# A change to a kernel

A Trainium2 kernel in raw Bass. Each change is traced through the code before it is run; then its result is given, and at the end why.

## The inputs

From the reference program:

~~~python
kernel_name = 'mk_conv_seq_d1_conv_nchw512_be1c3b'
_drawn_inputs = setup_inputs
def setup_inputs(seed: int = 0):
    np.random.seed(seed)
    _w = jnp.asarray
    def _rec_inputs():
        import jax
        import jax.numpy as jnp
        _gk = jax.random.key(seed)
        x = 7.22e-05 + 1 * jax.random.normal(jax.random.fold_in(_gk, 1), (16, 512, 32, 32), jnp.float32)
        return x
    x = _rec_inputs()
    def _L0_conv_setup():
        import jax, jax.numpy as jnp
        import numpy as np
        EPS_W = 0.0001
        EPS_PIX = 1e-08
        B_CONTRIB = 0.3
        def normalize_weight(w, eps=EPS_W):
            O = w.shape[0]
            fan_in = w.size // O
            wf = w.reshape(O, fan_in)
            n = jnp.linalg.norm(wf, axis=1, keepdims=True)
            alpha = np.float32(np.sqrt(1.0 / fan_in, dtype=np.float32))
            return (wf / (eps + alpha * n)).reshape(w.shape)
        def pixnorm(x, eps=EPS_PIX):
            return x / jnp.sqrt(jnp.mean(x * x, axis=-1, keepdims=True) + eps)
        key = jax.random.key(seed)
        k1, k2, k3 = jax.random.split(key, 3)
        B, C, H, W = (16, 512, 32, 32)
        x = jax.random.normal(k1, (B, C, H, W), dtype=jnp.float32)
        w_proj = jax.random.normal(k2, (3 * C, C, 1, 1), dtype=jnp.float32)
        w_out = jax.random.normal(k3, (C, C, 1, 1), dtype=jnp.float32)
        return {'x': x, 'w_proj': w_proj, 'w_out': w_out}
    _L0_conv_all = _L0_conv_setup()
    _L0_conv_in = {k: v for k, v in _L0_conv_all.items() if k in ('w_proj', 'w_out', )}
    del _L0_conv_all
    return {
        "x": x,
        "L0_conv_w_proj": _L0_conv_in["w_proj"],
        "L0_conv_w_out": _L0_conv_in["w_out"],
    }
def setup_inputs(seed=0):
    import zlib
    import numpy as np
    out = dict(_drawn_inputs(seed))
    spreads = {}
    factors = {}
    for name, (base, spread) in spreads.items():
        noise = np.random.default_rng([zlib.crc32(name.encode()), seed]).standard_normal(out[name].shape)
        drawn = base * np.exp(spread * noise) if base else spread * noise
        out[name] = jnp.asarray(drawn.astype(out[name].dtype))
    for name, factor in factors.items():
        out[name] = (out[name] * factor).astype(out[name].dtype)
    return out
~~~

## The kernel

This version passes the check below. Lines that stand in the diff are not repeated here, as marked.

~~~python
from contextlib import ExitStack
from math import sqrt
import numpy as np
import concourse.bass as bass
from concourse import mybir
F32 = mybir.dt.float32
F32R = mybir.dt.float32r
F16 = mybir.dt.float16
I32 = mybir.dt.int32
ACT = mybir.ActivationFunctionType
ALU = mybir.AluOpType
AX = mybir.AxisListType
P = 128
B, C, H, W = 16, 512, 32, 32
N = H * W
D = 64
HEADS = C // D
PAIRS = HEADS // 2
O3 = 3 * C
CT = C // P
NT = N // P
NH = 512
PAIR_O = 6 * D
EPS_W = 1e-4
EPS_PIX = 1e-8
B_CONTRIB = 0.3
A_C, B_C = np.float32(1.0 - B_CONTRIB), np.float32(B_CONTRIB)
DIV = float(np.sqrt(A_C * A_C + B_C * B_C, dtype=np.float32))
FAN_IN = float(np.sqrt(C, dtype=np.float32))
ALPHA = float(np.sqrt(1.0 / C, dtype=np.float32))
QK_SCALE = 1.0 / sqrt(sqrt(D))
QK_UP = 2.0 ** 10
V_UP = 2.0 ** 12
WO_UP = 2.0 ** 14
# ... lines 35 to 56 stand in the diff
    wp_in = w_proj.rearrange("(m p) c a b -> p m (c a b)", p=P)
    wo_in = w_out.rearrange("(m p) c a b -> p m (c a b)", p=P)
    WP_TILES, WO_TILES = O3 // P, C // P
    W_TILES = WP_TILES + WO_TILES
    W_GROUPS = W_TILES // 4
    with ExitStack() as ctx:
        def sb(name, shape, dt):
            return ctx.enter_context(nc.sbuf_tensor(name, shape, dt))
        def pb(name, shape, dt):
            return ctx.enter_context(nc.psum_tensor(name, shape, dt))
        def sem(name):
            return ctx.enter_context(nc.semaphore(name))
        wpT_hi = sb("wpT_hi", [P, CT, O3], F32R)
# ... lines 70 to 82 stand in the diff
        rs_unit = sb("rs_unit", [P, NT, 6], F32)
        qk_pair = sb("qk_pair", [P, NT, 2, 5 * D], F16)
        qkT = sb("qkT", [P, 2, 3, N], F16)
        VCOLS = 2 * D + 1
        v_pair = sb("v_pair", [P, 4, NT, VCOLS + 1], F16)
        e_tile = sb("e_tile", [P, 2, 2, NH], F32)
        probs = sb("probs", [P, 2, 2, NT, NH], F16)
# ... lines 90 to 102 stand in the diff
        ps_score = pb("ps_score", [P, 2, 2, NH], F32)
        ps_pv = pb("ps_pv", [P, 2, NH], F32)
        ps_proj = pb("ps_proj", [P, NH], F32)
        ps_aux = pb("ps_aux", [P, NH], F32)
        ps_aux16 = ps_aux[:, :].bitcast(F16)
        w_loaded = [sem(f"w_loaded{g}") for g in range(W_GROUPS)]
        ident_made = sem("ident_made")
        consts_set = sem("consts_set")
        w_squared = sem("w_squared")
        w_step = sem("w_step")
        w_scaled = sem("w_scaled")
        w_turned = sem("w_turned")
        w_high = sem("w_high")
        w_low = sem("w_low")
        x_loaded = [sem(f"x_loaded{i}") for i in range(2)]
        x_high = sem("x_high")
        x_split = sem("x_split")
        proj_done = sem("proj_done")
        squared = sem("squared")
        proj_copied = sem("proj_copied")
        reduced = sem("reduced")
        norm_step = sem("norm_step")
        scaled = sem("scaled")
        qk_high = sem("qk_high")
        v_high = sem("v_high")
        qk_low = sem("qk_low")
        v_low = sem("v_low")
        qk_turned = sem("qk_turned")
        qkT_copied = sem("qkT_copied")
# ... lines 132 to 137 stand in the diff
        pv_inverted = sem("pv_inverted")
        pv_added = sem("pv_added")
        res_scaled = sem("res_scaled")
        res_high = sem("res_high")
        res_low = sem("res_low")
        res_turned = sem("res_turned")
        resT_copied = sem("resT_copied")
        out_done = sem("out_done")
        x_res_loaded = [sem(f"x_res_loaded{i}") for i in range(2)]
        out_added = sem("out_added")
        out_scaled = sem("out_scaled")
        out_stored = [sem(f"out_stored{i}") for i in range(2)]
        def after(eng, semaphore, count):
            if isinstance(count, int) and count <= 0:
# ... lines 152 to 165 stand in the diff
                body(b)
            body(B - 1, nxt=False)
            body(B, cur=False, nxt=False)
# ... lines 169 to 179 stand in the diff
            def load_x(b, piece):
                n = 8 * b + piece
                after(sp, x_split, n - 1)
                sp.dma_start(x_raw[:, piece % 2, :],
                             x_in[bass.ds(b, 1), piece // 2, :, (piece % 2) * NH:(piece % 2 + 1) * NH]
                             .rearrange("a p n -> p (a n)")).then_inc(x_loaded[piece % 2], 16)
            def load_residual(b, k):
                after(sp, out_stored[k % 2], 16 * (4 * b + k // 2))
                sp.dma_start(x_res[:, k % 2, :],
                             x_in[bass.ds(b, 1), k // 2, :, (k % 2) * NH:(k % 2 + 1) * NH]
                             .rearrange("a p n -> p (a n)")).then_inc(x_res_loaded[k % 2], 16)
            def store(b, k):
                sp.wait_ge(out_scaled, 8 * b + k + 1)
                sp.dma_start(out_v[bass.ds(b, 1), k // 2, :, (k % 2) * NH:(k % 2 + 1) * NH]
                             .rearrange("a p n -> p (a n)"),
# ... lines 195 to 209 stand in the diff
                sp.dma_start(w_raw[:, 4 * g:4 * g + 4, :], src).then_inc(w_loaded[g], 16)
            timeline(sp, task)
            for i in range(2):
                sp.wait_ge(out_stored[i], 16 * 4 * B)
        @block.scalar
        def _(act):
            def square(b, n):
                act.wait_ge(proj_done, 32 * b + n + 1)
# ... lines 218 to 238 stand in the diff
                after(act, scores_done, 8 * (8 * b + h - 1))
                act.activation(qkT[:, h % 2, a, :], ps_aux16, ACT.Copy).then_inc(qkT_copied, 1)
            def exp(b, t):
                act.wait_ge(scores_done, SLOTS * b + t + 1)
# ... lines 243 to 248 stand in the diff
                act.activation(pv_low[:, t % 2, :], ps_pv[:, t % 2, D + 1:VCOLS], ACT.Copy) \
                    .then_inc(pv_low_copied, 1)
            def finish(b, k):
                act.wait_ge(out_added, 8 * b + k + 1)
# ... lines 253 to 275 stand in the diff
                    act.wait_ge(w_squared, m)
                act.activation(w_scratch, w_raw[:, m, :], ACT.Square,
                               accum_out=w_sumsq[:, m:m + 1]).then_inc(w_squared, 1)
            for m in range(W_TILES):
                act.wait_ge(w_turned, m + 1)
                turned = ps_score[:, m % 2, 0, :].rearrange("p (t o) -> p t o", o=P)
                if m < WP_TILES:
                    act.activation(wpT_hi[:, :, m * P:(m + 1) * P], turned, ACT.Copy).then_inc(w_high, 1)
                else:
                    o = (m - WP_TILES) * P
                    act.activation(woT_hi[:, :, o:o + P], turned, ACT.Copy, scale=WO_UP).then_inc(w_high, 1)
            act.wait_ge(consts_set, 4)
# ... lines 288 to 313 stand in the diff
            def reduce(b, n):
                dve.wait_ge(squared, 32 * b + n + 1)
                if n % NT == 0:
                    after(dve, norm_step, (RSQRT_STEPS + 2) * (4 * b + n // NT))
# ... lines 318 to 359 stand in the diff
            def add_low(b, t):
                it = t % 4
                if it == 0:
                    after(dve, res_low, 16 * b + t // 4)
                dve.wait_ge(pv_low_copied, SLOTS * b + t + 1)
                dve.reciprocal(inv_sum[:, it:it + 1], ps_pv[:, t % 2, D:D + 1]).then_inc(pv_inverted, 1)
                dve.tensor_tensor(pv_sum[:, it, :], ps_pv[:, t % 2, 0:D], pv_low[:, t % 2, :],
                                  ALU.add).then_inc(pv_added, 1)
            def split_res(b, u):
                h, half = u // 2, u % 2
                cols = slice((h % 2) * D, (h % 2 + 1) * D)
# ... lines 371 to 391 stand in the diff
                dve.scalar_tensor_tensor(out=x_res[:, k % 2, :], in0=ps_aux[:, :],
                                         scalar=float(B_C) / float(A_C) / (V_UP * WO_UP),
# ... lines 394 to 428 stand in the diff
            dve.memset(unit[:, :, 0:2], sqrt(D) * QK_SCALE * QK_UP).then_inc(consts_set, 1)
            dve.memset(unit[:, :, 2:3], sqrt(D) * V_UP).then_inc(consts_set, 1)
            dve.wait_ge(consts_set, 4)
# ... lines 432 to 439 stand in the diff
            dve.wait_ge(w_step, n + 2)
            dve.tensor_scalar(w_rs[:, :], w_rs[:, :], FAN_IN, None, ALU.mult).then_inc(w_step, 1)
            dve.wait_ge(w_step, n + 3)
            dve.reciprocal(w_rs[:, :], w_rs[:, :]).then_inc(w_step, 1)
            dve.wait_ge(w_step, n + 4)
            for m in range(W_TILES):
                dve.tensor_scalar(w_raw[:, m, :], w_raw[:, m, :], w_rs[:, m:m + 1], None,
                                  ALU.mult).then_inc(w_scaled, 1)
            for m in range(W_TILES):
                dve.wait_ge(w_high, m + 1)
                turned = ps_score[:, m % 2, 0, :].rearrange("p (t o) -> p t o", o=P)
                if m < WP_TILES:
                    cols = slice(m * P, (m + 1) * P)
                    dve.tensor_tensor(wpT_lo[:, :, cols], turned, wpT_hi[:, :, cols].bitcast(F32),
                                      ALU.subtract).then_inc(w_low, 1)
                else:
                    cols = slice((m - WP_TILES) * P, (m - WP_TILES + 1) * P)
                    dve.scalar_tensor_tensor(out=woT_lo[:, :, cols], in0=turned, scalar=WO_UP,
                                             in1=woT_hi[:, :, cols], op0=ALU.mult,
                                             op1=ALU.subtract).then_inc(w_low, 1)
            dve.wait_ge(w_turned, W_TILES)
# ... lines 461 to 486 stand in the diff
                    pe.wait_ge(copied, per * (b + e) + count)
            def turn_qk(b, m, s):
# ... lines 489 to 496 stand in the diff
                                      qk_pair[:, nt, h % 2, first:first + 2 * D], ident16[:, :])
                mm.then_inc(qk_turned, 1)
            def score(b, t):
                h, half, k = t // HEAD_SLOTS, t // UNIT_SLOTS % 2, t % UNIT_SLOTS
                if t % HEAD_SLOTS == 0:
                    pe.wait_ge(qkT_copied, 3 * (8 * b + h + 1))
                after(pe, exp_done, SLOTS * b + t - 1)
                q = qkT[:, h % 2, 0, half * NH:(half + 1) * NH]
                for jj in range(2):
                    keys = slice((2 * k + jj) * P, (2 * k + jj + 1) * P)
                    pe.matmul(ps_score[:, t % 2, jj, :], qkT[:, h % 2, 1, keys], q, start=True, stop=False)
                    mm = pe.matmul(ps_score[:, t % 2, jj, :], qkT[:, h % 2, 2, keys], q,
                                   start=False, stop=True)
                mm.then_inc(scores_done, 1)
            def attend(b, t):
                u, it = t // 4, t % 4
# ... lines 513 to 520 stand in the diff
                    parts = [(0, VCOLS), (1, D + 1)]
                    if jt == NT - 1:
                        parts.reverse()
                    for part, cols in parts:
                        mm = pe.matmul(ps_pv[:, t % 2, 0:cols], probs[:, u % 2, part, jt, queries],
                                       v_pair[:, h % 4, jt, 0:cols], start=(jt == 0 and part == 0),
                                       stop=(jt == NT - 1 and part == 0))
                mm.then_inc(pv_done, 1)
            def turn_res(b, m, s):
                p, part = m // 2, m % 2
# ... lines 531 to 576 stand in the diff
            pe.wait_ge(consts_set, 4)
            timeline(pe, task)
_INS = {"x": "x", "L0_conv_w_proj": "w_proj", "L0_conv_w_out": "w_out"}
def kernel(**inputs):
    import concourse.bacc as _bacc
    from concourse.bass_utils import run_bass_kernel_spmd as _run
    nc = _bacc.Bacc("TRN2", target_bir_lowering=False, num_devices=1)
    arrays, args = {}, []
    for name, short in _INS.items():
        a = np.ascontiguousarray(inputs[name])
        arrays[f"in_{short}"] = a
        args.append(nc.dram_tensor(f"in_{short}", a.shape, mybir.dt.from_np(a.dtype),
                                   kind="ExternalInput").ap())
    args.append(nc.dram_tensor("out_0", (B, C, H, W), F32, kind="ExternalOutput").ap())
    prepare_and_attend(nc, *args)
    r = _run(nc, [arrays], core_ids=[0])
    return r.results[0]["out_0"]
~~~

## The check

Each version is built for the chip and then run in the instruction-level simulator with its race detector on. The run must end, and the outputs must be finite and agree with the reference within bounds. A version can fail by a data race, a semaphore race, a deadlock, NaN or inf, wrong values, a read of memory that it has not written, or a refusal by the build. The simulator fills memory that was never written with NaN and refuses most reads of bytes that still belong to an earlier tile.

## Change 1, to the kernel above

~~~diff
--- before.py
+++ after.py
@@ -35,22 +35,36 @@
 PROB_SHIFT = 3.0
 RSQRT_SEED = 1597463007.0
 SLOTS = 64
+TICKS = 4
 UNIT_SLOTS = 4
 HEAD_SLOTS = 8
 PAIR_SLOTS = 16
-PROJ_AT = [PAIR_SLOTS * p - 24 + o for p in range(PAIRS) for o in (0, 1, 3, 4, 6, 7, 9, 10)]
-NORM_AT = [PAIR_SLOTS * p - 13 for p in range(PAIRS)]
-SCALE_AT = [PAIR_SLOTS * p - 12 + hh for p in range(PAIRS) for hh in range(2)]
-HIGH_AT = [PAIR_SLOTS * p - 11 + hh for p in range(PAIRS) for hh in range(2)]
-LOW_AT = [PAIR_SLOTS * p - 10 + hh for p in range(PAIRS) for hh in range(2)]
-TURN_QK_AT = [PAIR_SLOTS * p + o for p in range(PAIRS) for o in (-7, -5, -3, 1, 3, 5)]
+def ticks(*offsets):
+    return [round(TICKS * (PAIR_SLOTS * p + o)) for p in range(PAIRS) for o in offsets]
+SCORE, EXP, HIGH_P, LOW_P = 1, 2, 3, 3
 PV_LAG = 5
-RES_AT = [UNIT_SLOTS * u + PV_LAG + 3 for u in range(2 * HEADS)]
-TURN_RES_AT = [PAIR_SLOTS * p + 23 + o for p in range(PAIRS) for o in range(2)]
-OUT_AT = [SLOTS + o for o in (10, 12, 14, 15, 16, 18, 20, 22)]
-SPLIT_AT = [-29, -29, -28, -28, -27, -27, -26, -26]
-FIRST_SLOT = -32
-LAST_SLOT = SLOTS + 26
+ATTEND, COPY_LOW, ADD_LOW = 0, 1, 2
+ACT_HIGH = (3,)
+PROJ_STEP = 0.75
+PROJ_AT = ticks(*[-24 + 0.5 + PROJ_STEP * i for i in range(2 * NT)])
+PROJ_COPY_AT = [at + 2 for at in PROJ_AT[1::2]]
+REDUCE_AT = [at + 5 for at in PROJ_AT[1::2]]
+NORM_AT = ticks(-11.75, -11.25, -10.75)
+SCALE_AT = ticks(-10.25, -9.75, -7.5, -6.75)
+HIGH_AT = ticks(-9.5, -9, -6.25, -5.75)
+LOW_AT = ticks(-8.75, -8.25, -7.75, -5.5, -5, -4.5)
+TURN_QK_AT = ticks(-4, -3, -2, 0.5, 2, 3.5)
+COPY_QKT_AT = [at + 1 for at in TURN_QK_AT]
+SPLIT_RES_AT = [TICKS * (UNIT_SLOTS * u + PV_LAG + 3) + 3 for u in range(2 * HEADS)]
+TURN_RES_AT = [round(TICKS * o) for o in (27.25, 28, 39, 40, 55, 56, 70, 71)]
+COPY_RES_AT = [at + 1 for at in TURN_RES_AT]
+OUT_AT = [round(TICKS * (SLOTS + o)) for k in (8.5, 10.5, 15, 19.5, 21, 22.5, 24, 25.5) for o in (k, k + 0.5)]
+ADD_OUT_AT = [at + 3 for at in OUT_AT[1::2]]
+FINISH_AT = [at + 4 for at in ADD_OUT_AT]
+SPLIT_AT = [round(TICKS * o) for o in (-29, -28.5, -28, -27.5, -27, -26.5, -26, -25.5)]
+X_HIGH_AT = [at - 2 for at in SPLIT_AT]
+FIRST_TICK = -33 * TICKS
+LAST_TICK = (SLOTS + 30) * TICKS
 def prepare_and_attend(nc, x, w_proj, w_out, out):
     x_in = x.rearrange("b (t p) h w -> b t p (h w)", p=P)
     out_v = out.rearrange("b (t p) h w -> b t p (h w)", p=P)
@@ -70,13 +84,13 @@
         wpT_lo = sb("wpT_lo", [P, CT, O3], F32R)
         woT_hi = sb("woT_hi", [P, CT, C], F16)
         woT_lo = sb("woT_lo", [P, CT, C], F16)
-        ident32 = sb("ident32", [P, P], F32)
         ident16 = sb("ident16", [P, P], F16)
         x_raw = sb("x_raw", [P, 2, NH], F32)
         x_hi = sb("x_hi", [P, CT, N], F32R)
         x_lo = sb("x_lo", [P, CT, N], F32R)
         proj = sb("proj", [P, NT, PAIR_O], F32)
         squares = sb("squares", [P, 2, PAIR_O], F32)
+        ident32 = squares[:, 0, 0:P]
         sumsq = sb("sumsq", [P, NT, 6], F32)
         rs = sb("rs", [P, NT, 6], F32)
         rs_t = sb("rs_t", [P, NT, 6], F32)
@@ -90,13 +104,13 @@
         pv_low = sb("pv_low", [P, 2, D], F32)
         pv_sum = sb("pv_sum", [P, 4, D], F32)
         inv_sum = sb("inv_sum", [P, 4], F32)
-        res_pair = sb("res_pair", [P, 2, NT, 2 * D], F16)
+        res_pair = sb("res_pair", [P, 2, 2, NT, 2 * D], F16)
         resT = sb("resT", [P, 2, CT, N], F16)
         x_res = sb("x_res", [P, 2, NH], F32)
         shift = sb("shift", [P, 1], F32)
         w_sumsq = sb("w_sumsq", [P, W_TILES], F32)
         w_rs = sb("w_rs", [P, W_TILES], F32)
-        w_rs_t = sb("w_rs_t", [P, W_TILES], F32)
+        w_rs_t = e_tile[:, 1, 0, 0:W_TILES]
         w_raw = probs[:, :, :, :, :].rearrange("p a b j n -> p (a b j n)").bitcast(F32) \
             .rearrange("p (m c) -> p m c", c=C)
         w_scratch = e_tile[:, 0, 0, :]
@@ -132,6 +146,7 @@
         scores_done = sem("scores_done")
         exp_done = sem("exp_done")
         probs_high = sem("probs_high")
+        probs_high_act = sem("probs_high_act")
         probs_low = sem("probs_low")
         pv_done = sem("pv_done")
         pv_low_copied = sem("pv_low_copied")
@@ -152,14 +167,15 @@
                 return
             eng.wait_ge(semaphore, count)
         def timeline(eng, task):
+            span = SLOTS * TICKS
             def body(b, prev=True, cur=True, nxt=True):
-                for s in range(SLOTS):
-                    if prev and s + SLOTS <= LAST_SLOT:
-                        task(b - 1, s + SLOTS)
+                for s in range(span):
+                    if prev and s + span <= LAST_TICK:
+                        task(b - 1, s + span)
                     if cur:
                         task(b, s)
-                    if nxt and s - SLOTS >= FIRST_SLOT:
-                        task(b + 1, s - SLOTS)
+                    if nxt and s - span >= FIRST_TICK:
+                        task(b + 1, s - span)
             body(-1, prev=False, cur=False)
             body(0, prev=False)
             with eng.Fori(1, B - 1) as b:
@@ -169,11 +185,11 @@
         block = ctx.enter_context(nc.Block())
         @block.gpsimd
         def _(pool):
-            pool.memset(ident32[:, :], 0.0).then_inc(ident_made, 1)
+            pool.memset(ident32, 0.0).then_inc(ident_made, 1)
             pool.memset(ident16[:, :], 0.0).then_inc(ident_made, 1)
             pool.wait_ge(ident_made, 2)
-            for t in (ident32, ident16):
-                pool.affine_select(out=t[:, :], in_=t[:, :], compare_op=ALU.not_equal, fill=1.0, base=0,
+            for t in (ident32, ident16[:, :]):
+                pool.affine_select(out=t, in_=t, compare_op=ALU.not_equal, fill=1.0, base=0,
                                    pattern=[[-1, P]], channel_multiplier=1).then_inc(ident_made, 1)
         @block.sync
         def _(sp):
@@ -195,15 +211,15 @@
                              x_res[:, k % 2, :]).then_inc(out_stored[k % 2], 16)
             def task(b, s):
                 for piece, at in enumerate(SPLIT_AT):
-                    if at - 2 == s:
+                    if at - 2 * TICKS == s:
                         load_x(b, piece)
-                if s == OUT_AT[0] - 2:
+                if s == OUT_AT[0] - 4 * TICKS:
                     load_residual(b, 0)
                     load_residual(b, 1)
-                for k, at in enumerate(OUT_AT):
+                for k, at in enumerate(FINISH_AT):
                     if at + 1 == s:
                         store(b, k)
-                        if k + 2 < len(OUT_AT):
+                        if k + 2 < len(FINISH_AT):
                             load_residual(b, k + 2)
             for g in range(W_GROUPS):
                 src = wp_in[:, 4 * g:4 * g + 4, :] if 4 * g < WP_TILES else wo_in
@@ -218,21 +234,29 @@
                 after(act, reduced, 32 * b + n - 1)
                 act.activation(squares[:, n % 2, :], ps_proj[:, 0:PAIR_O], ACT.Square).then_inc(squared, 1)
             def copy_proj(b, n):
-                if n % NT == 0:
-                    after(act, qk_low, 8 * b + 2 * (n // NT))
-                    after(act, v_low, 8 * b + 2 * (n // NT))
+                if n % (NT // 2) == 0:
+                    done = 8 * b + n // (NT // 2) - 1
+                    after(act, qk_low, 2 * done)
+                    after(act, v_low, done)
                 act.activation(proj[:, n % NT, :], ps_proj[:, 0:PAIR_O], ACT.Copy).then_inc(proj_copied, 1)
-            def high(b, h):
-                hh = h % 2
-                act.wait_ge(scaled, 8 * b + h + 1)
-                after(act, qk_turned, 3 * (8 * b + h - 1))
-                src = proj[:, :, hh * 3 * D:(hh + 1) * 3 * D].rearrange("p n (g d) -> p n g d", d=D)
-                act.activation(qk_pair[:, :, hh, 0:D], src[:, :, 0, :], ACT.Copy).then_inc(qk_high, 1)
-                k_twice = qk_pair[:, :, hh, D:5 * D].rearrange("p n (e g d) -> p n e g d", g=2, d=D)
-                act.activation(k_twice[:, :, :, 1, :], src[:, :, 1:2, :].broadcast_to([P, NT, 2, D]),
-                               ACT.Copy).then_inc(qk_high, 1)
-                after(act, pv_done, 8 * (8 * b + h - 3))
-                act.activation(v_pair[:, h % 4, :, 0:D], src[:, :, 2, :], ACT.Copy).then_inc(v_high, 1)
+            def high(b, j, part):
+                p, tiles = j // 2, slice((j % 2) * NT // 2, (j % 2 + 1) * NT // 2)
+                src = proj[:, tiles, :].rearrange("p n (h g d) -> p n h g d", g=3, d=D)
+                dst = qk_pair[:, tiles, :, :]
+                if part == 0:
+                    act.wait_ge(scaled, 2 * (8 * b + j + 1))
+                    after(act, qk_turned, 6 * (4 * b + p))
+                    act.activation(dst[:, :, :, 0:D], src[:, :, :, 0, :], ACT.Copy).then_inc(qk_high, 1)
+                    after(act, pv_done, PAIR_SLOTS * (4 * b + p - 1))
+                    heads = slice(2 * (p % 2), 2 * (p % 2) + 2)
+                    act.activation(v_pair[:, heads, tiles, 0:D].rearrange("p h n d -> p n h d"),
+                                   src[:, :, :, 2, :], ACT.Copy).then_inc(v_high, 1)
+                else:
+                    for hh in range(2):
+                        twice = dst[:, :, hh, D:5 * D].rearrange("p n (e g d) -> p n e g d", g=2, d=D)
+                        act.activation(twice[:, :, :, 1, :],
+                                       src[:, :, hh, 1:2, :].broadcast_to([P, NT // 2, 2, D]),
+                                       ACT.Copy).then_inc(qk_high, 1)
             def copy_qkT(b, m):
                 h, a = m // 3, m % 3
                 act.wait_ge(qk_turned, 24 * b + m + 1)
@@ -243,6 +267,21 @@
                 after(act, probs_low, SLOTS * b + t - 1)
                 act.activation(e_tile[:, t % 2, :, :], ps_score[:, t % 2, :, :], ACT.Exp,
                                bias=shift[:, 0:1], scale=1.0 / (QK_UP * QK_UP)).then_inc(exp_done, 1)
+            def high_probs(b, t):
+                u, k = t // UNIT_SLOTS, t % UNIT_SLOTS
+                after(act, pv_done, UNIT_SLOTS * (16 * b + u - 1))
+                act.wait_ge(exp_done, SLOTS * b + t + 1)
+                act.activation(probs[:, u % 2, 0, 2 * k:2 * k + 2, :], e_tile[:, t % 2, :, :],
+                               ACT.Copy).then_inc(probs_high_act, 1)
+            def high_x(b, piece):
+                ct, half = piece // 2, slice((piece % 2) * NH, (piece % 2 + 1) * NH)
+                act.wait_ge(x_loaded[piece % 2], 16 * (4 * b + piece // 2 + 1))
+                after(act, proj_done, 32 * b)
+                act.activation(x_hi[:, ct, half], x_raw[:, piece % 2, :], ACT.Copy).then_inc(x_high, 1)
+            def copy_resT(b, m):
+                act.wait_ge(res_turned, 8 * b + m + 1)
+                after(act, out_done, 8 * b)
+                act.activation(resT[:, m % 2, m // 2, :], ps_aux16, ACT.Copy).then_inc(resT_copied, 1)
             def copy_low(b, t):
                 act.wait_ge(pv_done, SLOTS * b + t + 1)
                 after(act, pv_added, SLOTS * b + t - 1)
@@ -253,23 +292,32 @@
                 act.activation(x_res[:, k % 2, :], x_res[:, k % 2, :], ACT.Copy,
                                scale=float(A_C) / DIV).then_inc(out_scaled, 1)
             def task(b, s):
-                if 0 <= s - PV_LAG < SLOTS:
-                    copy_low(b, s - PV_LAG)
-                if 0 <= s < SLOTS:
-                    exp(b, s)
-                for n, at in enumerate(PROJ_AT):
+                slot, tick = divmod(s, TICKS)
+                if 0 <= slot - PV_LAG < SLOTS and tick == COPY_LOW:
+                    copy_low(b, slot - PV_LAG)
+                if 0 <= slot < SLOTS and tick == EXP:
+                    exp(b, slot)
+                if 0 <= slot < SLOTS and tick == HIGH_P and slot % UNIT_SLOTS in ACT_HIGH:
+                    high_probs(b, slot)
+                for n, at in enumerate(PROJ_COPY_AT):
                     if at == s:
                         square(b, n)
                         copy_proj(b, n)
-                for h, at in enumerate(HIGH_AT):
-                    if at == s:
-                        high(b, h)
-                for m, at in enumerate(TURN_QK_AT):
+                for j, at in enumerate(HIGH_AT):
+                    if at == s:
+                        high(b, j // 2, j % 2)
+                for m, at in enumerate(COPY_QKT_AT):
                     if at == s:
                         copy_qkT(b, m)
-                for k, at in enumerate(OUT_AT):
-                    if at + 1 == s:
+                for m, at in enumerate(COPY_RES_AT):
+                    if at == s:
+                        copy_resT(b, m)
+                for k, at in enumerate(FINISH_AT):
+                    if at == s:
                         finish(b, k)
+                for piece, at in enumerate(X_HIGH_AT):
+                    if at == s:
+                        high_x(b, piece)
             for m in range(W_TILES):
                 act.wait_ge(w_loaded[m // 4], 16)
                 if m:
@@ -288,26 +336,23 @@
             timeline(act, task)
         @block.vector
         def _(dve):
-            def rsqrt(y, a, t, step, done):
+            def rsqrt_seed(y, a, step):
                 dve.tensor_scalar(y.bitcast(I32), a.bitcast(I32), -0.5, RSQRT_SEED, ALU.mult, ALU.add) \
                    .then_inc(step, 1)
-                for i in range(4):
+            def rsqrt_newton(y, a, t, step, done, first, end):
+                for i in range(first, end):
+                    dve.wait_ge(step, done + 3 * i)
+                    dve.tensor_tensor(t, y, y, ALU.mult).then_inc(step, 1)
                     dve.wait_ge(step, done + 3 * i + 1)
-                    dve.tensor_tensor(t, y, y, ALU.mult).then_inc(step, 1)
-                    dve.wait_ge(step, done + 3 * i + 2)
                     dve.scalar_tensor_tensor(out=t, in0=t, scalar=-0.5, in1=a, op0=ALU.mult,
                                              op1=ALU.mult).then_inc(step, 1)
-                    dve.wait_ge(step, done + 3 * i + 3)
+                    dve.wait_ge(step, done + 3 * i + 2)
                     dve.scalar_tensor_tensor(out=y, in0=t, scalar=1.5, in1=y, op0=ALU.add,
                                              op1=ALU.mult).then_inc(step, 1)
-                dve.wait_ge(step, done + 13)
             RSQRT_STEPS = 13
             def split_x(b, piece):
                 n = 8 * b + piece
                 ct, half = piece // 2, slice((piece % 2) * NH, (piece % 2 + 1) * NH)
-                dve.wait_ge(x_loaded[piece % 2], 16 * (4 * b + piece // 2 + 1))
-                after(dve, proj_done, 32 * b)
-                dve.tensor_copy(x_hi[:, ct, half], x_raw[:, piece % 2, :]).then_inc(x_high, 1)
                 dve.wait_ge(x_high, n + 1)
                 dve.tensor_tensor(x_lo[:, ct, half], x_raw[:, piece % 2, :],
                                   x_hi[:, ct, half].bitcast(F32), ALU.subtract).then_inc(x_split, 1)
@@ -318,42 +363,57 @@
                 dve.tensor_reduce(sumsq[:, n % NT, :],
                                   squares[:, n % 2, :].rearrange("p (g d) -> p g d", d=D), AX.X,
                                   ALU.add).then_inc(reduced, 1)
-            def norms(b, p):
-                dve.wait_ge(reduced, 32 * b + NT * (p + 1))
-                after(dve, scaled, 8 * b + 2 * p)
+            def norms(b, p, part):
                 done = (RSQRT_STEPS + 2) * (4 * b + p)
-                dve.tensor_scalar(sumsq[:, :, :], sumsq[:, :, :], D * EPS_PIX, None, ALU.add) \
-                   .then_inc(norm_step, 1)
-                dve.wait_ge(norm_step, done + 1)
-                rsqrt(rs[:, :, :], sumsq[:, :, :], rs_t[:, :, :], norm_step, done + 1)
-                dve.tensor_tensor(rs[:, :, :], rs[:, :, :], rs_unit[:, :, :], ALU.mult).then_inc(norm_step, 1)
-            def scale(b, h):
-                p, hh = h // 2, h % 2
+                if part == 0:
+                    dve.wait_ge(reduced, 32 * b + NT * (p + 1))
+                    after(dve, scaled, 4 * (4 * b + p))
+                    dve.tensor_scalar(sumsq[:, :, :], sumsq[:, :, :], D * EPS_PIX, None, ALU.add) \
+                       .then_inc(norm_step, 1)
+                    dve.wait_ge(norm_step, done + 1)
+                    rsqrt_seed(rs[:, :, :], sumsq[:, :, :], norm_step)
+                    rsqrt_newton(rs[:, :, :], sumsq[:, :, :], rs_t[:, :, :], norm_step, done + 2, 0, 1)
+                elif part == 1:
+                    rsqrt_newton(rs[:, :, :], sumsq[:, :, :], rs_t[:, :, :], norm_step, done + 2, 1, 3)
+                else:
+                    rsqrt_newton(rs[:, :, :], sumsq[:, :, :], rs_t[:, :, :], norm_step, done + 2, 3, 4)
+                    dve.wait_ge(norm_step, done + RSQRT_STEPS + 1)
+                    dve.tensor_tensor(rs[:, :, :], rs[:, :, :], rs_unit[:, :, :], ALU.mult) \
+                       .then_inc(norm_step, 1)
+            def scale(b, j):
+                p, tiles = j // 4, slice(2 * (j % 4), 2 * (j % 4) + 2)
                 dve.wait_ge(proj_copied, 32 * b + NT * (p + 1))
                 dve.wait_ge(norm_step, (RSQRT_STEPS + 2) * (4 * b + p + 1))
-                v = proj[:, :, hh * 3 * D:(hh + 1) * 3 * D].rearrange("p n (g d) -> p n g d", d=D)
-                r = rs[:, :, hh * 3:(hh + 1) * 3].unsqueeze(3).broadcast_to([P, NT, 3, D])
+                v = proj[:, tiles, :].rearrange("p n (g d) -> p n g d", d=D)
+                r = rs[:, tiles, :].unsqueeze(3).broadcast_to([P, 2, 6, D])
                 dve.tensor_tensor(v, v, r, ALU.mult).then_inc(scaled, 1)
-            def low(b, h):
-                hh = h % 2
-                src = proj[:, :, hh * 3 * D:(hh + 1) * 3 * D].rearrange("p n (g d) -> p n g d", d=D)
-                dst = qk_pair[:, :, hh, 0:4 * D].rearrange("p n (g e d) -> p n g e d", e=2, d=D)
-                dve.wait_ge(qk_high, 2 * (8 * b + h + 1))
-                dve.tensor_tensor(dst[:, :, :, 1, :], src[:, :, 0:2, :], dst[:, :, :, 0, :],
-                                  ALU.subtract).then_inc(qk_low, 1)
-                dve.wait_ge(v_high, 8 * b + h + 1)
-                dve.tensor_tensor(v_pair[:, h % 4, :, D + 1:VCOLS], src[:, :, 2, :],
-                                  v_pair[:, h % 4, :, 0:D], ALU.subtract).then_inc(v_low, 1)
+            def low(b, j, part):
+                p, tiles = j // 2, slice((j % 2) * NT // 2, (j % 2 + 1) * NT // 2)
+                src = proj[:, tiles, :].rearrange("p n (h g d) -> p n h g d", g=3, d=D)
+                if part < 2:
+                    dst = qk_pair[:, tiles, part, 0:4 * D].rearrange("p n (g e d) -> p n g e d", e=2, d=D)
+                    dve.wait_ge(qk_high, 3 * (8 * b + j + 1))
+                    dve.tensor_tensor(dst[:, :, :, 1, :], src[:, :, part, 0:2, :], dst[:, :, :, 0, :],
+                                      ALU.subtract).then_inc(qk_low, 1)
+                else:
+                    heads = slice(2 * (p % 2), 2 * (p % 2) + 2)
+                    dve.wait_ge(v_high, 8 * b + j + 1)
+                    v = v_pair[:, heads, tiles, :].rearrange("p h n d -> p n h d")
+                    dve.tensor_tensor(v[:, :, :, D + 1:VCOLS], src[:, :, :, 2, :], v[:, :, :, 0:D],
+                                      ALU.subtract).then_inc(v_low, 1)
+            dve_high = [k for k in range(UNIT_SLOTS) if k not in ACT_HIGH]
             def split_probs_high(b, t):
                 u, k = t // UNIT_SLOTS, t % UNIT_SLOTS
                 dve.wait_ge(exp_done, SLOTS * b + t + 1)
-                if k == 0:
-                    after(dve, pv_done, UNIT_SLOTS * (16 * b + u - 1))
+                after(dve, pv_done, UNIT_SLOTS * (16 * b + u - 1))
                 dve.tensor_copy(probs[:, u % 2, 0, 2 * k:2 * k + 2, :], e_tile[:, t % 2, :, :]) \
                    .then_inc(probs_high, 1)
             def split_probs_low(b, t):
                 u, k = t // UNIT_SLOTS, t % UNIT_SLOTS
-                dve.wait_ge(probs_high, SLOTS * b + t + 1)
+                if k in ACT_HIGH:
+                    dve.wait_ge(probs_high_act, len(ACT_HIGH) * (16 * b + u) + ACT_HIGH.index(k) + 1)
+                else:
+                    dve.wait_ge(probs_high, len(dve_high) * (16 * b + u) + dve_high.index(k) + 1)
                 dve.tensor_tensor(probs[:, u % 2, 1, 2 * k:2 * k + 2, :], e_tile[:, t % 2, :, :],
                                   probs[:, u % 2, 0, 2 * k:2 * k + 2, :], ALU.subtract) \
                    .then_inc(probs_low, 1)
@@ -371,21 +431,17 @@
                 dve.wait_ge(pv_added, 4 * (16 * b + u + 1))
                 dve.wait_ge(pv_inverted, 4 * (16 * b + u + 1))
                 if u % 4 == 0:
-                    after(dve, res_turned, 2 * (4 * b + u // 4))
+                    after(dve, res_turned, 2 * (4 * b + u // 4 - 1))
                 dve.tensor_tensor(pv_sum[:, :, :], pv_sum[:, :, :],
                                   inv_sum[:, :].unsqueeze(2).broadcast_to([P, 4, D]),
                                   ALU.mult).then_inc(res_scaled, 1)
                 dve.wait_ge(res_scaled, 16 * b + u + 1)
-                dve.tensor_copy(res_pair[:, 0, 4 * half:4 * half + 4, cols], pv_sum[:, :, :]) \
+                dve.tensor_copy(res_pair[:, u // 4 % 2, 0, 4 * half:4 * half + 4, cols], pv_sum[:, :, :]) \
                    .then_inc(res_high, 1)
                 dve.wait_ge(res_high, 16 * b + u + 1)
-                dve.tensor_tensor(res_pair[:, 1, 4 * half:4 * half + 4, cols], pv_sum[:, :, :],
-                                  res_pair[:, 0, 4 * half:4 * half + 4, cols],
+                dve.tensor_tensor(res_pair[:, u // 4 % 2, 1, 4 * half:4 * half + 4, cols], pv_sum[:, :, :],
+                                  res_pair[:, u // 4 % 2, 0, 4 * half:4 * half + 4, cols],
                                   ALU.subtract).then_inc(res_low, 1)
-            def copy_resT(b, m):
-                dve.wait_ge(res_turned, 8 * b + m + 1)
-                after(dve, out_done, 8 * b)
-                dve.tensor_copy(resT[:, m % 2, m // 2, :], ps_aux16).then_inc(resT_copied, 1)
             def add_out(b, k):
                 dve.wait_ge(out_done, 8 * b + k + 1)
                 dve.wait_ge(x_res_loaded[k % 2], 16 * (4 * b + k // 2 + 1))
@@ -394,35 +450,34 @@
                                          in1=x_res[:, k % 2, :], op0=ALU.mult,
                                          op1=ALU.add).then_inc(out_added, 1)
             def task(b, s):
-                if 0 <= s - PV_LAG < SLOTS:
-                    add_low(b, s - PV_LAG)
-                if 0 <= s < SLOTS:
-                    split_probs_high(b, s)
-                    split_probs_low(b, s)
-                for n, at in enumerate(PROJ_AT):
+                slot, tick = divmod(s, TICKS)
+                for n, at in enumerate(REDUCE_AT):
                     if at == s:
                         reduce(b, n)
-                for p, at in enumerate(NORM_AT):
-                    if at == s:
-                        norms(b, p)
-                for h, at in enumerate(SCALE_AT):
-                    if at == s:
-                        scale(b, h)
-                for h, at in enumerate(LOW_AT):
-                    if at == s:
-                        low(b, h)
-                for u, at in enumerate(RES_AT):
-                    if at == s:
-                        split_res(b, u)
-                for m, at in enumerate(TURN_RES_AT):
-                    if at == s:
-                        copy_resT(b, m)
-                for k, at in enumerate(OUT_AT):
+                for j, at in enumerate(NORM_AT):
+                    if at == s:
+                        norms(b, j // 3, j % 3)
+                for j, at in enumerate(SCALE_AT):
+                    if at == s:
+                        scale(b, j)
+                for j, at in enumerate(LOW_AT):
+                    if at == s:
+                        low(b, j // 3, j % 3)
+                for k, at in enumerate(ADD_OUT_AT):
                     if at == s:
                         add_out(b, k)
                 for piece, at in enumerate(SPLIT_AT):
                     if at == s:
                         split_x(b, piece)
+                if 0 <= slot - PV_LAG < SLOTS and tick == ADD_LOW:
+                    add_low(b, slot - PV_LAG)
+                for u, at in enumerate(SPLIT_RES_AT):
+                    if at == s:
+                        split_res(b, u)
+                if 0 <= slot < SLOTS and tick == HIGH_P and slot % UNIT_SLOTS not in ACT_HIGH:
+                    split_probs_high(b, slot)
+                if 0 <= slot < SLOTS and tick == LOW_P:
+                    split_probs_low(b, slot)
             dve.memset(v_pair[:, :, :, D:D + 1], 1.0).then_inc(consts_set, 1)
             dve.memset(shift[:, :], PROB_SHIFT).then_inc(consts_set, 1)
             unit = rs_unit[:, :, :].rearrange("p n (h g) -> p (n h) g", g=3)
@@ -432,8 +487,10 @@
             dve.wait_ge(w_squared, W_TILES)
             dve.tensor_scalar(w_sumsq[:, :], w_sumsq[:, :], 1e-30, None, ALU.max).then_inc(w_step, 1)
             dve.wait_ge(w_step, 1)
-            rsqrt(w_rs[:, :], w_sumsq[:, :], w_rs_t[:, :], w_step, 1)
+            rsqrt_seed(w_rs[:, :], w_sumsq[:, :], w_step)
+            rsqrt_newton(w_rs[:, :], w_sumsq[:, :], w_rs_t, w_step, 2, 0, 4)
             n = 1 + RSQRT_STEPS
+            dve.wait_ge(w_step, n)
             dve.tensor_tensor(w_rs[:, :], w_rs[:, :], w_sumsq[:, :], ALU.mult).then_inc(w_step, 1)
             dve.wait_ge(w_step, n + 1)
             dve.tensor_scalar(w_rs[:, :], w_rs[:, :], ALPHA, EPS_W, ALU.mult, ALU.add).then_inc(w_step, 1)
@@ -461,26 +518,28 @@
             timeline(dve, task)
         @block.tensor
         def _(pe):
-            def project(b, n):
+            def project(b, n, part):
                 p, nt = n // NT, n % NT
-                if n == 0:
+                if n == 0 and part == 0:
                     pe.wait_ge(x_split, 8 * (b + 1))
-                after(pe, proj_copied, 32 * b + n)
+                if part == 0:
+                    after(pe, proj_copied, 32 * b + n)
                 pix, cols = slice(nt * P, (nt + 1) * P), slice(p * PAIR_O, (p + 1) * PAIR_O)
-                for ct in range(CT):
+                for ct in range(part * CT // 2, (part + 1) * CT // 2):
                     pe.matmul(ps_proj[:, 0:PAIR_O], x_hi[:, ct, pix], wpT_hi[:, ct, cols],
                               start=(ct == 0), stop=False)
                     pe.matmul(ps_proj[:, 0:PAIR_O], x_hi[:, ct, pix], wpT_lo[:, ct, cols],
                               start=False, stop=False)
                     mm = pe.matmul(ps_proj[:, 0:PAIR_O], x_lo[:, ct, pix], wpT_hi[:, ct, cols],
                                    start=False, stop=(ct == CT - 1))
-                mm.then_inc(proj_done, 1)
+                if part == 1:
+                    mm.then_inc(proj_done, 1)
             def aux_free(b, s):
                 users = [(at, qkT_copied, 24, m + 1) for m, at in enumerate(TURN_QK_AT)]
                 users += [(at, resT_copied, 8, m + 1) for m, at in enumerate(TURN_RES_AT)]
-                users += [(at, out_added, 8, k + 1) for k, at in enumerate(OUT_AT)]
-                past = [(at + SLOTS * e, copied, per, count, e) for at, copied, per, count in users
-                        for e in (-1, 0, 1) if at + SLOTS * e < s
+                users += [(at, out_added, 8, k + 1) for k, at in enumerate(OUT_AT[0::2])]
+                past = [(at + SLOTS * TICKS * e, copied, per, count, e) for at, copied, per, count in users
+                        for e in (-1, 0, 1) if at + SLOTS * TICKS * e < s
                         and not (isinstance(b, int) and not 0 <= b + e < B)]
                 if past:
                     at, copied, per, count, e = max(past, key=lambda u: u[0])
@@ -489,8 +548,8 @@
                 h, a = m // 3, m % 3
                 first = (0, 2 * D, 3 * D)[a]
                 if a == 0:
-                    pe.wait_ge(qk_high, 2 * (8 * b + h + 1))
-                    pe.wait_ge(qk_low, 8 * b + h + 1)
+                    pe.wait_ge(qk_high, 6 * (4 * b + h // 2 + 1))
+                    pe.wait_ge(qk_low, 4 * (4 * b + h // 2 + 1))
                 aux_free(b, s)
                 for nt in range(NT):
                     mm = pe.transpose(ps_aux16[:, nt * P:(nt + 1) * P],
@@ -513,8 +572,8 @@
                 h = u // 2
                 if it == 0:
                     pe.wait_ge(probs_low, 4 * (16 * b + u + 1))
-                    pe.wait_ge(v_high, 8 * b + h + 1)
-                    pe.wait_ge(v_low, 8 * b + h + 1)
+                    pe.wait_ge(v_high, 2 * (4 * b + h // 2 + 1))
+                    pe.wait_ge(v_low, 2 * (4 * b + h // 2 + 1))
                 after(pe, pv_added, SLOTS * b + t - 1)
                 queries = slice(it * P, (it + 1) * P)
                 for jt in range(NT):
@@ -531,46 +590,49 @@
                 pe.wait_ge(res_low, 16 * b + 4 * (p + 1))
                 aux_free(b, s)
                 for it in range(NT):
-                    mm = pe.transpose(ps_aux16[:, it * P:(it + 1) * P], res_pair[:, part, it, :],
+                    mm = pe.transpose(ps_aux16[:, it * P:(it + 1) * P], res_pair[:, p % 2, part, it, :],
                                       ident16[:, :])
                 mm.then_inc(res_turned, 1)
-            def project_out(b, k, s):
-                if k == 0:
+            def project_out(b, k, part, s):
+                if k == 0 and part == 0:
                     pe.wait_ge(resT_copied, 8 * (b + 1))
-                aux_free(b, s)
+                if part == 0:
+                    aux_free(b, s)
                 rows, pix = slice((k // 2) * P, (k // 2 + 1) * P), slice((k % 2) * NH, (k % 2 + 1) * NH)
-                for ct in range(CT):
+                for ct in range(part * CT // 2, (part + 1) * CT // 2):
                     pe.matmul(ps_aux[:, :], woT_hi[:, ct, rows], resT[:, 0, ct, pix],
                               start=(ct == 0), stop=False)
                     pe.matmul(ps_aux[:, :], woT_hi[:, ct, rows], resT[:, 1, ct, pix],
                               start=False, stop=False)
                     mm = pe.matmul(ps_aux[:, :], woT_lo[:, ct, rows], resT[:, 0, ct, pix],
                                    start=False, stop=(ct == CT - 1))
-                mm.then_inc(out_done, 1)
+                if part == 1:
+                    mm.then_inc(out_done, 1)
             def task(b, s):
-                if 0 <= s - PV_LAG < SLOTS:
-                    attend(b, s - PV_LAG)
-                if 0 <= s < SLOTS:
-                    score(b, s)
-                for n, at in enumerate(PROJ_AT):
-                    if at == s:
-                        project(b, n)
+                slot, tick = divmod(s, TICKS)
+                if 0 <= slot - PV_LAG < SLOTS and tick == ATTEND:
+                    attend(b, slot - PV_LAG)
+                if 0 <= slot < SLOTS and tick == SCORE:
+                    score(b, slot)
+                for j, at in enumerate(PROJ_AT):
+                    if at == s:
+                        project(b, j // 2, j % 2)
                 for m, at in enumerate(TURN_QK_AT):
                     if at == s:
                         turn_qk(b, m, s)
                 for m, at in enumerate(TURN_RES_AT):
                     if at == s:
                         turn_res(b, m, s)
-                for k, at in enumerate(OUT_AT):
-                    if at == s:
-                        project_out(b, k, s)
+                for j, at in enumerate(OUT_AT):
+                    if at == s:
+                        project_out(b, j // 2, j % 2, s)
             pe.wait_ge(ident_made, 4)
             for m in range(W_TILES):
                 pe.wait_ge(w_scaled, m + 1)
                 after(pe, w_low, m - 1)
                 for ct in range(CT):
                     mm = pe.transpose(ps_score[:, m % 2, 0, ct * P:(ct + 1) * P],
-                                      w_raw[:, m, ct * P:(ct + 1) * P], ident32[:, :])
+                                      w_raw[:, m, ct * P:(ct + 1) * P], ident32)
                 mm.then_inc(w_turned, 1)
             pe.wait_ge(w_high, W_TILES)
             pe.wait_ge(w_low, W_TILES)
~~~

### Trace

1. Inventory of the hunks.
- Constants: slots become 4 ticks each. All `*_AT` tables, `FIRST_TICK = -132` and `LAST_TICK = 376` are new, and projection is spaced by `PROJ_STEP = 0.75`.
- Buffers: `ident32` aliases `squares[:, 0, 0:P]`, `w_rs_t` aliases `e_tile[:, 1, 0, ...]`, and `res_pair` gains a pair dimension.
- New semaphore `probs_high_act`; `timeline` runs over 256 ticks.
- Pool: identities are built through APs.
- SP: loads and stores are retimed.
- ACT: `copy_proj` and `high` are regrouped into half-pairs, and `high_probs`, `high_x` and `copy_resT` are added.
- DVE: the rsqrt is split, `norms` has three parts, `scale` works by two tiles, `low` has three parts, and the probability split is shared with ACT. The task order changes.
- PE: `project` and `project_out` are split in two parts, `aux_free` counts ticks, and the waits in `turn_qk` and `attend` are rescaled.

2. Does the `ident32` alias survive its use? The PE transposes of `w_raw` read it before any projection. ACT first writes `squares[:, 0, :]` after `act.wait_ge(proj_done, 32 * b + n + 1)`, so `proj_done >= 1`. The Trainium skill's TensorE page has matmuls complete in program order, so the transposes are over by then. This closes.

3. Does the `w_rs_t` alias survive? It occupies buffer 1 of `e_tile`, while `w_scratch` is in buffer 0. The first exp into buffer 1 waits for `scores_done`, which follows `pe.wait_ge(w_low, W_TILES)`; the DVE preamble ends later than the last use of `w_rs_t`. This closes.

4. rsqrt counts. After the add, `norm_step = done + 1`; the seed makes it `done + 2`. Newton is called with base `done + 2` and waits `base + 3*i`, `+1`, `+2`. After i=3 the value is `done + 14`, and `RSQRT_STEPS + 1 = 14`. The final multiply gives 15, equal to `RSQRT_STEPS + 2`. The weight version uses base 2 and ends at 14, matching `n = 14`. The counts close.

5. Projection times for pair 0, with `TICKS * (-23.5 + 0.75 * i)`, i from 0 to 15: tick -94 for i=0, -91 for i=1, -49 for i=15. Tile n=0 ends at -91, n=6 (i=13) at -55, n=7 (i=15) at -49.
`PROJ_COPY_AT` adds 2: n=0 at -89, n=7 at -47.
`REDUCE_AT` adds 5: n=0 at -86, n=6 at -50, n=7 at -44.

6. Does the norm of pair 0 come after its last reduction? `NORM_AT = ticks(-11.75, -11.25, -10.75)` gives -47, -45, -43. On DVE, `norms(b, 0, 0)` at tick -47 runs
`dve.wait_ge(reduced, 32 * b + NT * (p + 1))`, which for b=0 is `reduced >= 8`.
`reduced` is incremented only by `dve.tensor_reduce(...).then_inc(reduced, 1)` in `reduce`, on this same DVE stream. By tick -47 the reductions issued are n=0 to n=6 (ticks -86 to -50), so the value can reach only 7. The eighth is issued at tick -44, behind the wait.

7. Could the task order or the timeline rescue it? `reduce` precedes `norms` within one tick, but the ticks here differ by 3. In `body(-1, prev=False, cur=False)`, batch 0 takes `s - span`, so tick -47 is s=209 and tick -44 is s=212; both are in the same straight stream, in that order. No other engine increments `reduced`. The DVE queue is in order, so the wait for 8 never passes with 7 available.
Pair 1 has the same shape: its last reduction is at 20 and its norm at 17, wanting 16 with 15 done.

8. Does something earlier fail or block? SP loads the first x piece at -124, ACT `high_x` runs at -118, DVE `split_x` at -116. The last piece is loaded at -110 and split at -102. For batch 0, `after(act, proj_done, 0)` returns at once. PE projection starts at -94 and waits for `x_split >= 8`, which is met. `square(0, n)` waits `reduced >= n - 1`: n=7 at tick -47 needs 6, available from -53. `copy_proj` for n=0 has `done = -1` and for n=4 `done = 0`, so no real wait. DVE reduction n needs `squared >= n + 1`, made by ACT at `PROJ_COPY_AT`, which is earlier. So everything flows up to DVE's wait at -47.

9. Consequences of that stop. DVE never does `scale`, so ACT stops in `high(0, 0, 0)` at tick -38 on `act.wait_ge(scaled, 2 * (8 * b + j + 1))`. No `qk_high` or `qk_low` arrives, so PE stops at `turn_qk` at -16, if the missing projection copies have not stopped it already. Every engine then waits.

10. The `aux_free` ties. `TURN_RES_AT` has `round(4 * 28) = 112`, and `TURN_QK_AT` for p=2 has `4 * (32 - 4) = 112`. `aux_free` looks only at `at < s`, so `turn_res(0, 1)` waits for the copy of tick 109 and not for `copy_qkT(0, 12)`. PE would overwrite `ps_aux` while ACT reads it. Likewise `OUT_AT` 334 - 256 = 78 meets `TURN_QK_AT` 78, so a transpose lands inside a split accumulation. These are real race orders, but they sit at ticks 112 and 78 of the later bodies, past the stop at -47.

11. The x refill. `high_x(1, 0)` falls on tick 256 - 118 = 138 of batch 0 and wants `proj_done >= 32`. The last projection part is at 98 + 45 = 143, and its part 0 at 140 wants `proj_copied >= 31`, whose copy is at ACT tick 139, behind the wait at 138. That is a second cycle, between ACT and PE, also later than the first.

12. PSUM and the split of `project`: parts 0 and 1 write only `ps_proj`, and matmuls in other banks between them leave its bits alone, since the skill's PSUM page limits a zero region to one bank. No fault before the stop.

13. Weighing. The DVE self-wait at tick -47 of batch 0 is certain on every schedule: it wants 8 increments of `reduced` from its own queue, with the eighth placed after the wait. It precedes the `ps_aux` races of ticks 112 and 78 and the ACT/PE cycle at 138. The forecast is a hang in the opening body, before any attention work.

Verdict before the run: it deadlocks (chance of passing: 2 in 100).

### Result

The version deadlocked.

~~~text
DeadlockException: Deadlock detected!
simulate(): machine quiescent with 56 timeline(s) still parked — deadlock:
  core 0 I-14115: parked on SemWait { wait: SyncWait { sync_type: semaphore, id: 96, ant_name: Some("barrier_Pool_Activation_PE_DVE_SP_gather"), wait_mode: sem_ge_imm, wait_value: Some(4), wait_reg: None }, receive_overhead_ns: 8 }
  core 0 I-3281: parked on SemWait { wait: SyncWait { sync_type: semaphore, id: 119, ant_name: Some("reduced"), wait_mode: sem_ge_imm, wait_value: Some(8), wait_reg: None }, receive_overhead_ns: 7 }
  core 0 I-465: parked on SemWait { wait: SyncWait { sync_type: semaphore, id: 121, ant_name: Some("scaled"), wait_mode: sem_ge_imm, wait_value: Some(2), wait_reg: None }, receive_overhead_ns: 8 }
[cut]
~~~

## Trying a fix

Steps 5 to 7 found it: I-3281 is DVE's `norms(0, 0, 0)`, parked on `reduced` at 8 with seven reductions issued; I-465 is ACT's `high`, parked on `scaled` at 2. The list is cut. The patch also separates the orders of steps 10 and 11.

~~~diff
--- before.py
+++ after.py
@@ -47,5 +47,5 @@
 ACT_HIGH = (3,)
 PROJ_STEP = 0.75
-PROJ_AT = ticks(*[-24 + 0.5 + PROJ_STEP * i for i in range(2 * NT)])
+PROJ_AT = ticks(*[-25 + PROJ_STEP * i for i in range(2 * NT)])
 PROJ_COPY_AT = [at + 2 for at in PROJ_AT[1::2]]
 REDUCE_AT = [at + 5 for at in PROJ_AT[1::2]]
@@ -54,8 +54,8 @@
 HIGH_AT = ticks(-9.5, -9, -6.25, -5.75)
 LOW_AT = ticks(-8.75, -8.25, -7.75, -5.5, -5, -4.5)
-TURN_QK_AT = ticks(-4, -3, -2, 0.5, 2, 3.5)
+TURN_QK_AT = ticks(-4, -3, -2, 0.5, 2, 3)
 COPY_QKT_AT = [at + 1 for at in TURN_QK_AT]
 SPLIT_RES_AT = [TICKS * (UNIT_SLOTS * u + PV_LAG + 3) + 3 for u in range(2 * HEADS)]
-TURN_RES_AT = [round(TICKS * o) for o in (27.25, 28, 39, 40, 55, 56, 70, 71)]
+TURN_RES_AT = [round(TICKS * o) for o in (27.25, 28.5, 39, 40, 55, 56, 70, 71)]
 COPY_RES_AT = [at + 1 for at in TURN_RES_AT]
 OUT_AT = [round(TICKS * (SLOTS + o)) for k in (8.5, 10.5, 15, 19.5, 21, 22.5, 24, 25.5) for o in (k, k + 0.5)]
~~~

Pair 0's last reduction moves to -50, before the norm at -47. The last projection part moves to 137, before the refill at 138. Transposes at 76 and 114 no longer meet the users at 78 and 112. The first copy of a pair now shares its tick with the previous pair's `v_low`, which needs no later ACT work. A fault in left-out lines, or another one hidden by the early stop, remains the risk. Chance of passing: 85 in 100.

The patched version passed the check.

The run confirms that the deadlock is gone with all three lines moved together; it proves neither transpose line alone, and the patched version was not run on a chip. The patch cures the fault: the eighth reduction really comes before the wait. It gives up a little of the chosen schedule, since projections begin six ticks earlier, and leaves one tick between the last projection part at 137 and the refill at 138.

## Why change 1 failed

The deciding rule comes from the code: each engine's stream is fixed by tick, so a wait cannot be met by an increment placed after it on the same engine. The Trainium skill calls VectorE a strict FIFO and lists unsatisfiable waits as a cause of hangs, so a chip would hang as well (not run). Before the change, the last `reduce` of pair 0 stood at slot -14 and `norms` at -13.

The trace in hindsight. The forecast was right, by the right cause: step 6 decided it. Step 8, "needs 6, available from -53": `reduce(0, 5)` is at -61 + 5 = -56. In step 9 the hedged case is the one that holds: with ACT stopped at -38, `project` of tile 9 at -24 wants `proj_copied >= 9` and only 8 exist, so PE stops there. The results settle neither the ties of step 10 nor the cycle of step 11, because no run had the norms cured and these left in. Both follow from the printed code, and the patched version has neither.

To carry over. When a software-pipelined kernel is retimed by tick tables, compute for each wait the tick of the last increment it needs. If that increment is on the same engine, it must come earlier in that engine's stream; also check the waits across engines for cycles, and tables sharing a PSUM buffer for equal ticks and for a user that falls between the two parts of a split accumulation.
